# A change to a kernel

A Trainium2 kernel in raw Bass. Each change is traced through the code before it is run; then its result is given, and at the end why.

## The inputs

From the reference program:

~~~python
kernel_name = 'mk_seq_preln_d1_jaxref_r8_a25073'
_drawn_inputs = setup_inputs
def setup_inputs(seed: int=0):
    np.random.seed(seed)
    _w = jnp.asarray
    def _L0_attn_setup():
        import jax, jax.numpy as jnp
        import numpy as np
        N_HEADS = 16
        N_KV_HEADS = 4
        HEAD_DIM = 128
        D_MODEL = 256
        SINK = 4
        WINDOW = 32
        B, T = (2, 256)
        def _sink_window_mask(t: int) -> jnp.ndarray:
            pos = jnp.arange(t)
            q = pos[:, None]
            k = pos[None, :]
            return (k <= q) & ((k < SINK) | (k >= q - WINDOW + 1))
        def _masked_softmax(scores: jnp.ndarray, mask: jnp.ndarray) -> jnp.ndarray:
            floor = jnp.finfo(scores.dtype).min
            ms = jnp.where(mask, scores, floor)
            row_max = jnp.max(ms, axis=-1, keepdims=True)
            row_max = jnp.where(jnp.isfinite(row_max), row_max, jnp.zeros_like(row_max))
            ex = jnp.exp(ms - row_max) * mask.astype(scores.dtype)
            denom = jnp.maximum(jnp.sum(ex, axis=-1, keepdims=True), 1e-09)
            return ex / denom
        key = jax.random.key(seed)
        k0, k1, k2, k3, k4 = jax.random.split(key, 5)
        s = 1.0 / np.sqrt(D_MODEL)
        return {'x': jax.random.normal(k0, (B, T, D_MODEL), dtype=jnp.float32), 'wq': jax.random.normal(k1, (N_HEADS * HEAD_DIM, D_MODEL), dtype=jnp.float32) * s, 'wk': jax.random.normal(k2, (N_KV_HEADS * HEAD_DIM, D_MODEL), dtype=jnp.float32) * s, 'wv': jax.random.normal(k3, (N_KV_HEADS * HEAD_DIM, D_MODEL), dtype=jnp.float32) * s, 'wo': jax.random.normal(k4, (D_MODEL, N_HEADS * HEAD_DIM), dtype=jnp.float32) * s}
    _L0_attn_in = _L0_attn_setup()
    def _L0_ffn_setup():
        import jax, jax.numpy as jnp
        import numpy as np
        QMAX = 127.0
        QMIN = -128.0
        key = jax.random.key(seed)
        k1, k2, k3 = jax.random.split(key, 3)
        B, N, D, O = (4, 512, 256, 256)
        x = jax.random.normal(k1, (B, N, D), dtype=jnp.float32)
        weight = jax.random.normal(k2, (O, D), dtype=jnp.float32)
        bias = jax.random.normal(k3, (O,), dtype=jnp.float32)
        return {'x': x, 'weight': weight, 'bias': bias}
    _L0_ffn_in = _L0_ffn_setup()
    _d = {'L0_attn_x': _L0_attn_in['x'], 'L0_attn_wq': _L0_attn_in['wq'], 'L0_attn_wk': _L0_attn_in['wk'], 'L0_attn_wv': _L0_attn_in['wv'], 'L0_attn_wo': _L0_attn_in['wo'], 'L0_ffn_weight': _L0_ffn_in['weight'], 'L0_ffn_bias': _L0_ffn_in['bias']}
    _x0 = _d['L0_attn_x']
    _d['L0_attn_x'] = jax.random.normal(jax.random.fold_in(jax.random.key(seed), 1), (16, 256, 256), dtype=_x0.dtype)
    del _x0
    return _d
def setup_inputs(seed=0):
    import zlib
    import numpy as np
    out = dict(_drawn_inputs(seed))
    spreads = {}
    factors = {}
    for name, (base, spread) in spreads.items():
        noise = np.random.default_rng([zlib.crc32(name.encode()), seed]).standard_normal(out[name].shape)
        drawn = base * np.exp(spread * noise) if base else spread * noise
        out[name] = jnp.asarray(drawn.astype(out[name].dtype))
    for name, factor in factors.items():
        out[name] = (out[name] * factor).astype(out[name].dtype)
    return out
~~~

## The kernel

This version passes the check below. Parts that the changes do not touch are left out, as marked.

~~~python
from contextlib import ExitStack
import concourse.bass as bass
from concourse import mybir
F32 = mybir.dt.float32
F16 = mybir.dt.float16
BF16 = mybir.dt.bfloat16
I32 = mybir.dt.int32
ALU = mybir.AluOpType
ACT = mybir.ActivationFunctionType
AX = mybir.AxisListType
B, T, D = 16, 256, 256
H, KV, HD = 16, 4, 128
NT = 9
STEP, WIN, KEYS = 28, 32, 64
P_UP = 32768.0
MAGIC = 12582912.0
NU = B * KV
FIRST = 7
CHUNKS = [(0, 8), (8, 9)]
PAIRS = [(0, 0), (0, 1), (1, 0)]
BANK_Q = (0, 1)
BANK_S = (2, 3)
BANK_PT = 2
BANK_F = 3
BANK_O = (4, 5)
BANK_KV = 6
BANK_OUT = 7
KV_TILE = ((0, 0), (1, 0), (1, 1), (0, 1))
def q0_of(s):
    return 0 if s == 0 else STEP * s + 4
def output_pieces(j):
    out = []
    for s in range(NT):
        c0, c1 = max(q0_of(s), 128 * j), min(q0_of(s + 1), 128 * j + 128)
        if c0 < c1:
            out.append((s, c0, c1))
    return out
def build(nc, x_d, wq_d, wk_d, wv_d, wo_d, wf_d, bias_d, mask_d, idh_d, idb_d, idf_d, out_d):
    with ExitStack() as ctx:
        def sb(name, shape, dt):
            return ctx.enter_context(nc.sbuf_tensor(name, shape, dt))
        def sem(name):
            return ctx.enter_context(nc.semaphore(name))
        X = sb("X", [128, 2 * B, D], F32)
        WqT = sb("WqT", [128, 2, 2, H * HD], F16)
        WkT = sb("WkT", [128, 2, 2, KV * HD], F16)
        WvT = sb("WvT", [128, 2, 2, KV * HD], F16)
        WoT = sb("WoT", [128, H, 2, D], F16)
        WfT = sb("WfT", [128, 2, D], BF16)
        wsrow = sb("wsrow", [128, D], F32)
        brow = sb("brow", [128, D], F32)
        mask = sb("mask", [128, NT, KEYS], F32)
        idh = sb("idh", [128, 128], F16)
        idb = sb("idb", [128, 128], BF16)
        idf = sb("idf", [128, 128], F32)
        big = sb("big", [128, KV, 1024], F32)
        pool16 = sb("pool16", [128, 8192], F16)
        wo32 = pool16[:, :].bitcast(F32).rearrange("p (g n) -> p g n", g=KV)
        small = sb("small", [128, 2, 1024], F32)
# ... lines 60 to 62 left out
        ones = sb("ones", [128, 128], F32)
        small_ones = sb("small_ones", [128, 128], F32)
        diag = sb("diag", [128, 2, 128], F32)
        am = sb("am", [128, 10], F32)
        up = sb("up", [128, 7], F32)
        dn = sb("dn", [128, 7], F32)
        esc = sb("esc", [128, KV], F32)
        osc = sb("osc", [128, 1], F32)
        ft = sb("ft", [128, 8], F32)
        cst = sb("cst", [128, 4], F32)
        st = sb("st", [128, 2, 2, 6], F32)
        mv = sb("mv", [128, 2, 2, 2], F32)
        rs = sb("rs", [128, 2, 2, 2], F32)
        xn = sb("xn", [128, 2, D], F32)
        xhl = sb("xhl", [128, 2, 2, D], F16)
        xT = sb("xT", [128, 2, 2, 2, T], F16)
        Qs = sb("Qs", [128, 2, 2, NT * 128], F16)
        Kw = sb("Kw", [128, 2, KV, 2, 8, KEYS], F16)
        Vn = sb("Vn", [128, 2, 2, 512], F16)
        VW0 = sb("VW0", [128, 8, 2, 512], F16)
        VW = [VW0[:, :, :, :],
              big[:, :, :].rearrange("p g n -> p (g n)").bitcast(F16).rearrange("p (w l n) -> p w l n", w=8, l=2)]
        Sm = sb("Sm", [128, 2, NT, KEYS], F32)
        mx = sb("mx", [128, 2, NT], F32)
        sm = sb("sm", [128, 2, NT], F32)
        sg = sb("sg", [128, 2, NT], F32)
        rr = sb("rr", [128, 2, NT], F32)
        E = sb("E", [128, 2, NT, KEYS], F32)
        Pn = small[:, :, 0:NT * KEYS].rearrange("p u (s k) -> p u s k", k=KEYS)
        PP = sb("PP", [128, 2, NT, 2, KEYS], F16)
        PT = sb("PT", [128, 2, 1024], F16)
        OT = pool16[:, 0:4096].rearrange("p (u l h t) -> p u l h t", u=2, l=2, h=4)
# ... lines 95 to 104 left out
        kept = nc.dram_tensor("values", (2, T, 2, 512), F16).ap()
        ps = ctx.enter_context(nc.psum_tensor("ps", [128, 8, 512], F32))
        banks = [ps[:, i, :] for i in range(8)]
        def half(i, dt):
            return banks[i].bitcast(dt)
        ld_x = [sem(f"ld_x{b}") for b in range(B)]
        ld_q = [sem(f"ld_q{g}") for g in range(KV)]
# ... lines 112 to 118 left out
        wf_ps = sem("wf_ps")
        xt_ps, k_ps, v_ps, q_ps = sem("xt_ps"), sem("k_ps"), sem("v_ps"), sem("q_ps")
        s_ps, pt_ps, o_ps, out_ps = sem("s_ps"), sem("pt_ps"), sem("o_ps"), sem("out_ps")
        ft_ps, fm_ps = sem("ft_ps"), sem("fm_ps")
        out_last_ps = [[sem(f"out_last_ps{g}{t}") for t in range(2)] for g in range(KV)]
        ln_h = sem("ln_h")
        k_h, v_h, q_h, expd = sem("k_h"), sem("v_h"), sem("q_h"), sem("expd")
        p_h, o_h = sem("p_h"), sem("o_h")
        f_t = sem("f_t")
        cst_ok, ln_st, ln_xn, xt_ok = sem("cst_ok"), sem("ln_st"), sem("ln_xn"), sem("xt_ok")
        osc_ok, esc_ok = sem("osc_ok"), sem("esc_ok")
        k_l, v_l, q_l = sem("k_l"), sem("v_l"), sem("q_l")
        s_m, s_mx, p_r = sem("s_m"), sem("s_mx"), sem("p_r")
        pt_ok, o_l = sem("pt_ok"), sem("o_l")
        f_x2, f_st, f_xn, f_s, f_xr, f_xq = (sem("f_x2"), sem("f_st"), sem("f_xn"), sem("f_s"),
                                             sem("f_xr"), sem("f_xq"))
        f_y, f_z, wf_s = sem("f_y"), sem("f_z"), sem("wf_s")
        z_ok, ld_z = sem("z_ok"), sem("ld_z")
        ln_rs, ln_l, s_d, p_n, p_l = (sem("ln_rs"), sem("ln_l"), sem("s_d"),
                                            sem("p_n"), sem("p_l"))
        f_d, f_n, f_pk = sem("f_d"), sem("f_n"), sem("f_pk")
        f_rs, f_o, f_xb = sem("f_rs"), sem("f_o"), sem("f_xb")
        TILES = ["k", "v"] + [f"q{g}" for g in range(KV)] + [f"o{g}" for g in range(KV)]
        SCALES = {"q0": 0, "q1": 1, "q2": 2, "q3": 3, "k": 4, "v": 5, "o": 6}
        SUMS_ORDER = ("k", "q0", "v", "q1", "q2", "q3", "o")
        SCALE_OPS = 3
# ... lines 145 to 149 left out
        def w_tile(name):
            if name[0] == "o":
                return wo32[:, int(name[1]), :].rearrange("p (h d) -> p h d", h=4)
            if name[0] == "q":
                return big[:, int(name[1]), :].rearrange("p (k r) -> p k r", k=2)
            return small[:, "kv".index(name), :].rearrange("p (k r) -> p k r", k=2)
        def w_loaded(name):
            return {"k": ld_k, "v": ld_v}.get(name) or (ld_o if name[0] == "o" else ld_q)[int(name[1])]
        def w_views(name, j):
            if name[0] == "o":
                h0 = 4 * int(name[1])
                dst = [WoT[:, h0:h0 + 4, l, :] for l in range(2)]
                js = slice(0, 4) if j is None else slice(2 * j, 2 * j + 2)
                return w_tile(name)[:, js, :], dst[0][:, js, :], dst[1][:, js, :], 6
            wt, at = {"k": (WkT, 0), "v": (WvT, 0)}.get(name) or (WqT, 512 * int(name[1]))
            n0, n1 = (0, 512) if j is None else (256 * j, 256 * j + 256)
            return (w_tile(name)[:, :, n0:n1], wt[:, :, 0, at + n0:at + n1], wt[:, :, 1, at + n0:at + n1], SCALES[name])
        def all_sums(name):
            return banks[BANK_OUT if name == "o" else BANK_O[1]][:, SCALES[name]:SCALES[name] + 1]
        x_v = x_d.rearrange("b (t p) d -> b p t d", p=128)
        out_v = out_d.rearrange("b (t p) d -> b p t d", p=128)
        wk_v = wk_d.rearrange("(k p) r -> p k r", p=128)
        wv_v = wv_d.rearrange("(k p) r -> p k r", p=128)
        wq_v = wq_d.rearrange("(k p) (g r) -> g p k r", p=128, g=KV)
        wo_v = wo_d.rearrange("(g h p) d -> g p h d", p=128, g=KV)
        b_v = bass.AP(bias_d.tensor, bias_d.offset, [[0, 128], [1, D]])
        def q_views(p, f):
            src = bass.AP(ps, 512 * BANK_Q[f], [[4096, 128], [256, 2], [STEP, NT], [1, 32]])
            dst = [bass.AP(Qs, ((p * 2 + l) * NT * 128) + 64 * f, [[4 * NT * 128, 128], [32, 2], [128, NT], [1, 32]])
                   for l in range(2)]
            return src, dst
        def k_bank(b, f):
            return BANK_F if (b, f) == (0, 0) else BANK_KV
        def k_views(b, f):
            src = bass.AP(ps, 512 * k_bank(b, f), [[4096, 128], [256, 2], [STEP, 8], [1, KEYS - 4]])
            snk = bass.AP(ps, 512 * k_bank(b, f), [[4096, 128], [256, 2], [0, 8], [1, 4]])
            return src, snk, [Kw[:, b % 2, 2 * f:2 * f + 2, l] for l in range(2)]
        def v_bank(b, t):
            return {(0, 1): BANK_OUT, (1, 1): BANK_F}.get((b, t), BANK_KV)
        def o_bank(u, j):
            return (BANK_Q if u in (NU - 3, NU - 1) else BANK_O)[j]
        def o_view(u, j):
            return banks[o_bank(u, j)][:, :].rearrange("p (h q) -> p h q", h=4), slice(128 * j, 128 * j + 128)
        def out_view(b, t):
            if b == B - 1:
                return banks[(BANK_OUT, BANK_F)[t]][:, 0:256]
            return banks[BANK_OUT][:, t * 256:t * 256 + 256]
        def xq_view(b, t):
            bank = {B - 2: BANK_PT, B - 1: (BANK_KV, BANK_O[0])[t]}.get(b, BANK_F)
            return half(bank, BF16)[:, 0:512].rearrange("p (k t) -> p k t", k=2)[:, :, t * 128:t * 128 + 128]
        def fm_view(b, t):
            bank = {B - 3: BANK_O[0], B - 2: BANK_PT, B - 1: (BANK_KV, BANK_O[0])[t]}.get(b, BANK_F)
            return banks[bank][:, t * 256:t * 256 + 256]
        def pt_bank(u):
            return BANK_KV if u in (NU - 4, NU - 3, NU - 1) else BANK_PT
        def at(lag, t):
            return (t - lag) // KV if t >= lag and (t - lag) % KV == 0 and (t - lag) // KV < B else None
        block = ctx.enter_context(nc.Block())
        @block.sync
        def _(sp):
            def load_x(b):
                sp.dma_start(X[:, 2 * b:2 * b + 2, :], x_v[b]).then_inc(ld_x[b], 16)
            def v_windows(b):
# ... lines 213 to 227 left out
                for i in range(2):
                    for ls, row in ((slice(0, 2), 0), (slice(0, 1), 64)):
# ... lines 230 to 233 left out
                        sp.dma_start(to[row:row + 4], sinks).then_inc(vw[i][p], 16)
                        sp.dma_start(to[row + 4:row + KEYS], keys).then_inc(vw[i][p], 16)
            def store(b):
                p = b % 2
                sp.wait_ge(f_o, 2 * b + 2 if b < B - 3 else B - 3 + b + 1)
                sp.dma_start(out_v[b], yo[:, p]).then_inc(out[p], 16)
            load_x(0)
            sp.dma_start(w_tile("k"), wk_v).then_inc(ld_k, 16)
            sp.dma_start(idh[:, :], idh_d).then_inc(ld_idh, 16)
            sp.dma_start(w_tile("q0"), wq_v[0]).then_inc(ld_q[0], 16)
            sp.dma_start(w_tile("v"), wv_v).then_inc(ld_v, 16)
# ... lines 245 to 274 left out
        def _(pe):
            def scale_sums(name):
                if name == "k":
                    pe.wait_ge(cst_ok, 3)
                else:
                    pe.wait_ge(w_s[SUMS_ORDER[SUMS_ORDER.index(name) - 1]], 1)
                if name == "o":
                    pe.wait_ge(v_l, 2)
                n = KV if name == "o" else 1
                pe.wait_ge(w_am[name], n)
                for c in range(SCALES[name], SCALES[name] + n):
                    a = pe.matmul(all_sums(name), small_ones[:, :], am[:, c:c + 1], start=(c == SCALES[name]), stop=(c == SCALES[name] + n - 1))
                a.then_inc(w_all[name], 1)
            def x_transpose(b):
# ... lines 289 to 292 left out
                for k in range(2):
                    for l in range(2):
                        for t in range(2):
                            a = pe.transpose(v[:, k, l, t * 128:t * 128 + 128], xhl[:, t, l, k * 128:k * 128 + 128], idh[:, :])
                a.then_inc(xt_ps, 1)
            def k_fill(b, f):
                if b == 0:
                    pe.wait_ge(w_l["k"], f + 1)
                for j in range(2):
                    g = 2 * f + j
                    n = 0
                    for k in range(2):
                        for wl, xl in PAIRS:
                            n += 1
                            a = pe.matmul(banks[k_bank(b, f)][:, j * 256:j * 256 + 256], WkT[:, k, wl, g * 128:g * 128 + 128],
                                          xT[:, b % 2, k, xl, :], start=(n == 1), stop=(n == 6))
                a.then_inc(k_ps, 1)
            def v_fill(b, t):
                if b == 0:
                    pe.wait_ge(w_l["v"], 2)
                n = 0
                for k in range(2):
                    for xl, wl in PAIRS:
                        n += 1
                        a = pe.matmul(banks[v_bank(b, t)][:, :], xT[:, b % 2, k, xl, t * 128:t * 128 + 128], WvT[:, k, wl, :],
                                      start=(n == 1), stop=(n == 6))
                a.then_inc(v_ps, 1)
            def q_fill(u, f):
                b, g = divmod(u, KV)
                if u:
                    pe.wait_ge(q_l, 2 * (u - 1) + f + 1)
                if b == 0:
                    pe.wait_ge(w_l[f"q{g}"], f + 1)
                if f == 0 and g == 0:
                    pe.wait_ge(xt_ok, b + 1)
                if f == 0 and u == 10:
                    pe.wait_ge(wf_s, 14)
                for j in range(2):
                    h = 4 * g + 2 * f + j
                    n = 0
                    for k in range(2):
                        for wl, xl in PAIRS:
                            n += 1
                            a = pe.matmul(banks[BANK_Q[f]][:, j * 256:j * 256 + 256], WqT[:, k, wl, h * 128:h * 128 + 128],
                                          xT[:, b % 2, k, xl, :], start=(n == 1), stop=(n == 6))
                a.then_inc(q_ps, 1)
            def scores(u):
                b, g = divmod(u, KV)
                p = u % 2
                pe.wait_ge(q_l, 2 * u + 2)
                if g in (0, 2):
                    pe.wait_ge(k_l, 2 * b + g // 2 + 1)
                for c, (s0, s1) in enumerate(CHUNKS):
                    if u >= NU - 2:
                        pe.wait_ge(pt_ok, NU - 4)
                        pe.wait_ge(s_m, u)
                        if c == 1 and u == NU - 2:
                            f_free(u - 1)
                    elif c == 0 and u > 1:
                        pe.wait_ge(pt_ok, u - 1)
                    elif u == 1:
                        pe.wait_ge(s_m, 1)
                    if c == 1 and u == 0:
                        pe.wait_ge(k_l, 1)
                    if c == 1 and 0 < u < NU - 2:
                        f_free(u - 1)
                    for s in range(s0, s1):
                        w = max(s - 1, 0)
                        for n, (ql, kl) in enumerate(PAIRS):
                            a = pe.matmul(banks[BANK_S[c]][:, (s - s0) * KEYS:(s - s0 + 1) * KEYS],
                                          Qs[:, p, ql, s * 128:s * 128 + 128], Kw[:, b % 2, g, kl, w, :],
                                          start=(n == 0), stop=(n == 2))
                    a.then_inc(s_ps, 1)
            def f_free(t):
                b, g = divmod(t, KV)
                if t == 1:
                    pe.wait_ge(xt_ok, 2)
                elif t == 2:
                    pe.wait_ge(v_l, 4)
                elif t == 8:
                    pe.wait_ge(wf_s, 13)
                elif g == 3 and b + 2 < B:
                    pe.wait_ge(xt_ok, b + 3)
                elif at(9, t) is not None:
                    pe.wait_ge(f_t, at(9, t) + 1)
                elif at(10, t) is not None and t < NU - 2:
                    pe.wait_ge(f_y, 2 * at(10, t) + 2)
            def kv_fill(t):
                b, g = divmod(t, KV)
                if g == 0:
                    pe.wait_ge(xt_ok, b + 2)
                pe.wait_ge(k_l if g < 2 else v_l, 2 * b + (2, 3, 3, 4)[g])
                kind, n = KV_TILE[g]
                (v_fill if kind else k_fill)(b + 1, n)
            def p_transpose(u):
                p = u % 2
                pe.wait_ge(p_l, u + 1)
                if u == NU - 4:
                    pe.wait_ge(k_l, 2 * B)
                elif u == NU - 3:
                    pe.wait_ge(pt_ok, u)
                elif u == NU - 1:
                    pe.wait_ge(pt_ok, u - 1)
                else:
                    pe.wait_ge(s_m, u + 2)
                v = half(pt_bank(u), F16).rearrange("p (h q) -> p h q", h=4)
                for s in reversed(range(NT)):
                    a = pe.transpose(v[:, :, STEP * s:STEP * s + 32], PP[:, p, s].rearrange("p l k -> p (l k)"), idh[:, :])
                a.then_inc(pt_ps, 1)
            def pv(u, j):
                b, g = divmod(u, KV)
                if j == 0:
                    pe.wait_ge(pt_ok, u + 1)
                    if g == 0 and b < 2:
                        pe.wait_ge(z_ok, 1) if b == 0 else pe.wait_ge(ld_z, 16)
                if g == 0:
                    pe.wait_ge(vw[j][b % 2], 64 * (b // 2 + 1))
                if u == NU - 3:
                    pe.wait_ge(q_l, 2 * (NU - 1) + j + 1)
                elif u > NU - 3:
                    pe.wait_ge(o_l, 2 * u + j - 3)
                    if u == NU - 2 and j == 0:
                        pe.wait_ge(f_y, 2 * (B - 2))
                elif u:
                    pe.wait_ge(o_l, 2 * u + j - 1)
                elif j == 1:
                    pe.wait_ge(w_s["q3"], 1)
                for s, c0, c1 in output_pieces(j):
                    w = max(s - 1, 0)
                    o = banks[o_bank(u, j)][:, :].rearrange("p (h q) -> p h q", h=4)[:, :, c0 - 128 * j:c1 - 128 * j]
                    pt = PT[:, u % 2].rearrange("p (h q) -> p h q", h=4)[:, :, c0:c1]
                    pe.matmul(o, VW[b % 2][:, w, 0, g * 128:g * 128 + 128], pt, start=True, stop=False)
                    a = pe.matmul(o, VW[b % 2][:, w, 1, g * 128:g * 128 + 128], pt, start=False, stop=True)
                a.then_inc(o_ps, 1)
            def out_proj(u, heads=range(4)):
# ... lines 428 to 434 left out
                for h in heads:
                    for t in range(2):
                        for n, (ol, wl) in enumerate(PAIRS):
                            first = g == 0 and h == 0 and t == 0 and n == 0
                            end = h == 3 and t == 1 and n == 2
                            a = pe.matmul(out_view(b, t), OT[:, p, ol, h, t * 128:t * 128 + 128],
                                          WoT[:, 4 * g + h, wl, :], start=first, stop=(end and g == KV - 1),
                                          skip_group_check=True)
                if heads[-1] == 3:
                    a.then_inc(out_ps, 1)
# ... lines 445 to 478 left out
            def ffn_last_t(t):
                pe.wait_ge(f_xq, B + t)
                if t == 0:
                    pe.wait_ge(pt_ok, NU)
                else:
                    pe.wait_ge(o_l, 2 * (NU - 1))
                for k in range(2):
                    a = pe.transpose(xq_view(B - 1, t)[:, k, :], xq[:, t, k * 128:k * 128 + 128], idb[:, :])
                a.then_inc(ft_ps, 1)
            def ffn_last_mm(t):
                pe.wait_ge(f_t, B + t)
                for k in range(2):
                    a = pe.matmul(fm_view(B - 1, t), xqT[:, k, t * 128:t * 128 + 128], WfT[:, k, :], start=(k == 0), stop=(k == 1))
                a.then_inc(fm_ps, 1)
            def ffn_weights():
                v = half(BANK_F, BF16)[:, 0:512].rearrange("p (k o) -> p k o", k=2)
                pe.wait_ge(wf_s, 12)
                pe.wait_ge(ld_idb, 16)
                pe.wait_ge(s_m, 9)
                for k in range(2):
                    for t in range(2):
                        a = pe.transpose(v[:, k, t * 128:t * 128 + 128], wfi[:, t, k * 128:k * 128 + 128], idb[:, :])
                a.then_inc(wf_ps, 1)
                pe.wait_ge(q_l, 2 * 9 + 1)
                pe.matmul(banks[0][:, 0:256], ones[:, :], diag[:, :, :].rearrange("p t o -> p (t o)"),
                          start=True, stop=True).then_inc(wf_ps, 1)
            pe.wait_ge(cst_ok, 3)
            for _ in range(13):
                pe.matmul(banks[BANK_S[0]][:, 0:128], small_ones[:, :], small_ones[:, :], start=True, stop=True)
            scale_sums("k")
            for _ in range(8):
                pe.matmul(banks[BANK_S[0]][:, 0:128], small_ones[:, :], small_ones[:, :], start=True, stop=True)
            pe.wait_ge(ld_idh, 16)
            x_transpose(0)
            scale_sums("q0")
            scale_sums("v")
            pe.wait_ge(xt_ok, 1)
            k_fill(0, 0)
            scale_sums("q1")
            q_fill(0, 0)
            q_fill(0, 1)
# ... lines 520 to 653 left out
        def _(act):
            def weight_squares(name):
                act.wait_ge(w_loaded(name), 16)
                src, hi, _, _ = w_views(name, None)
                n, c = ("o", SCALES["o"] + int(name[1])) if name[0] == "o" else (name, SCALES[name])
                act.activation(hi, src, ACT.Square, accum_out=am[:, c:c + 1]).then_inc(w_am[n], 1)
            def weight_high(name, js=(0, 1)):
                whole = len(js) == 2
                act.wait_ge(w_s["o" if name[0] == "o" else name], SCALE_OPS)
                src, hi, _, c = w_views(name, None if whole else js[0])
                act.activation(hi, src, ACT.Copy, scale=up[:, c:c + 1]).then_inc(w_h[name], len(js))
            def ln_split(b):
                act.wait_ge(ln_xn, 2 * b + 2)
                if b:
                    act.wait_ge(xt_ps, b)
                act.activation(xhl[:, :, 0, :], xn[:, :, :], ACT.Copy).then_inc(ln_h, 1)
            def k_high(b, f):
                src, snk, dst = k_views(b, f)
                act.wait_ge(k_ps, 2 * b + f + 1)
                act.activation(dst[0][:, :, :, 4:KEYS], src, ACT.Copy)
                act.activation(dst[0][:, :, :, 0:4], snk, ACT.Copy).then_inc(k_h, 1)
            def v_high(b, t):
                act.wait_ge(v_ps, 2 * b + t + 1)
                if b and t == 0:
                    act.wait_ge(vd[(b - 1) % 2], 32 * ((b - 1) // 2 + 1))
                act.activation(Vn[:, t, 0, :], banks[v_bank(b, t)][:, :], ACT.Copy).then_inc(v_h, 1)
            def q_high(u, f):
                src, dst = q_views(u % 2, f)
                act.wait_ge(q_ps, 2 * u + f + 1)
                act.activation(dst[0], src, ACT.Copy).then_inc(q_h, 1)
            def exps(u):
                p = u % 2
                act.wait_ge(s_d, u + 1)
                if u < KV:
                    act.wait_ge(esc_ok, u + 1)
                act.activation(E[:, p], Sm[:, p], ACT.Exp, scale=esc[:, u % KV:u % KV + 1]).then_inc(expd, 1)
            def x_evac(b):
                act.wait_ge(xt_ps, b + 1)
                act.activation(xT[:, b % 2].rearrange("p k l t -> p (k l t)"),
                               half(BANK_F, F16), ACT.Copy).then_inc(xt_ok, 1)
            def pt_evac(u):
                act.wait_ge(pt_ps, u + 1)
                act.activation(PT[:, u % 2], half(pt_bank(u), F16), ACT.Copy).then_inc(pt_ok, 1)
            def ffn_t_evac(b):
                act.wait_ge(ft_ps, b + 1)
                if b:
                    act.wait_ge(fm_ps, b)
                src = bass.AP(ps, 512 * (BANK_PT if b == B - 2 else BANK_F), [[4096, 128], [1, 256]]).bitcast(BF16)
                act.activation(xqT[:, :, :], src.rearrange("p (k t) -> p k t", k=2), ACT.Copy).then_inc(f_t, 1)
            def ffn_last_t_evac(t):
                act.wait_ge(ft_ps, B + t)
                if t == 0:
                    act.wait_ge(fm_ps, B - 1)
                act.activation(xqT[:, :, t * 128:t * 128 + 128], xq_view(B - 1, t), ACT.Copy).then_inc(f_t, 1)
            def ffn_centre():
                act.wait_ge(f_st, 4 * (B - 1))
                for t in range(2):
                    act.activation(xn2[:, t, :], X[:, 2 * (B - 2) + t, :], ACT.Identity, bias=mv2[:, t, 0:1], scale=-1.0).then_inc(f_d, 1)
            def ffn_scaled():
                act.wait_ge(f_rs, 2 * (B - 1))
                act.wait_ge(f_d, 2)
                for t in range(2):
                    act.activation(xr[:, t, :], xn2[:, t, :], ACT.Copy, scale=rs2[:, t, 0:1]).then_inc(f_n, 1)
            def last_centre(t):
                act.wait_ge(f_st, 4 * (B - 1) + 2 * t + 2)
                act.wait_ge(f_n, 2)
                act.activation(xn2[:, t, :], X[:, 2 * (B - 1) + t, :], ACT.Identity, bias=mv2[:, t, 0:1], scale=-1.0).then_inc(f_d, 1)
            def last_scaled(t):
                act.wait_ge(f_rs, 2 * (B + t))
                act.wait_ge(f_d, 3 + t)
                act.wait_ge(f_xq, B - 1)
                act.activation(xr[:, t, :], xn2[:, t, :], ACT.Copy, scale=rs2[:, t, 0:1]).then_inc(f_n, 1)
            def p_high(u):
                p = u % 2
                act.wait_ge(p_n, u + 1)
                if u > 1:
                    act.wait_ge(pt_ps, u - 1)
                act.activation(PP[:, p, :, 0, :], Pn[:, p], ACT.Copy).then_inc(p_h, 1)
            def o_high(u, j):
                src, cols = o_view(u, j)
# ... lines 734 to 739 left out
                elif j == 0 and u > 1:
                    act.wait_ge(out_ps, u - 1)
                act.activation(OT[:, u % 2, 0, :, cols], src, ACT.Copy, scale=1.0 / P_UP).then_inc(o_h, 1)
            weight_squares("k")
            ln_split(0)
# ... lines 745 to 883 left out
        def _(dve):
            def ln_stats(b):
                p = b % 2
                dve.wait_ge(ld_x[b], 16)
                for t in range(2):
                    dve.bn_stats(st[:, p, t, :], X[:, 2 * b + t, :]).then_inc(ln_st, 1)
                    dve.wait_ge(ln_st, 4 * b + 2 * t + 1)
                    dve.bn_aggr(mv[:, p, t, :], st[:, p, t, :]).then_inc(ln_st, 1)
            def ln_norm(b):
                p = b % 2
                dve.wait_ge(ln_rs, 2 * b + 2)
                if b:
                    dve.wait_ge(ln_l, b)
                for t in range(2):
                    dve.tensor_scalar(xn[:, t, :], X[:, 2 * b + t, :], mv[:, p, t, 0:1], rs[:, p, t, 0:1],
                                      ALU.subtract, ALU.mult).then_inc(ln_xn, 1)
            def k_low(b, f):
                src, snk, dst = k_views(b, f)
                dve.wait_ge(k_h, 2 * b + f + 1)
                dve.tensor_tensor(dst[1][:, :, :, 4:KEYS], src, dst[0][:, :, :, 4:KEYS], ALU.subtract)
                dve.tensor_tensor(dst[1][:, :, :, 0:4], snk, dst[0][:, :, :, 0:4], ALU.subtract).then_inc(k_l, 1)
            def v_low(b, t):
                dve.wait_ge(v_h, 2 * b + t + 1)
                dve.tensor_tensor(Vn[:, t, 1, :], banks[v_bank(b, t)][:, :], Vn[:, t, 0, :], ALU.subtract).then_inc(v_l, 1)
            def q_low(u, f):
                src, dst = q_views(u % 2, f)
                dve.wait_ge(q_h, 2 * u + f + 1)
                dve.tensor_tensor(dst[1], src, dst[0], ALU.subtract).then_inc(q_l, 1)
            def s_mask(u):
                p = u % 2
                dve.wait_ge(s_ps, 2 * u + 2)
                if u == 0:
                    dve.wait_ge(ld_mask, 16)
                both = bass.AP(ps, 512 * BANK_S[0], [[4096, 128], [KEYS, NT], [1, KEYS]])
                dve.tensor_tensor(Sm[:, p], both, mask[:, :, :], ALU.add).then_inc(s_m, 1)
            def s_peak(u):
                p = u % 2
                dve.wait_ge(s_m, u + 1)
                dve.tensor_reduce(mx[:, p, :], Sm[:, p], AX.X, ALU.max).then_inc(s_mx, 1)
            def probs(u):
                p = u % 2
                dve.wait_ge(expd, u + 1)
                dve.tensor_reduce(sm[:, p, :], E[:, p], AX.X, ALU.add).then_inc(p_r, 1)
                dve.wait_ge(p_r, 3 * u + 1)
                dve.tensor_scalar(sg[:, p, :], sm[:, p, :], 1e-9, 1.0 / P_UP, ALU.max, ALU.mult).then_inc(p_r, 1)
                dve.wait_ge(p_r, 3 * u + 2)
                dve.reciprocal(rr[:, p, :], sg[:, p, :]).then_inc(p_r, 1)
            def o_low(u, j):
                src, cols = o_view(u, j)
                dve.wait_ge(o_h, 2 * u + j + 1)
                dve.scalar_tensor_tensor(OT[:, u % 2, 1, :, cols], src, 1.0 / P_UP, OT[:, u % 2, 0, :, cols],
                                         ALU.mult, ALU.subtract).then_inc(o_l, 1)
            def ffn_residual(b):
                x2 = X[:, 2 * b:2 * b + 2, :]
                dve.wait_ge(out_ps, KV * b + 4)
                if b == 0:
                    dve.wait_ge(osc_ok, 1)
                dve.scalar_tensor_tensor(x2, banks[BANK_OUT][:, :].rearrange("p (t d) -> p t d", t=2), osc[:, 0:1],
                                         x2, ALU.mult, ALU.add).then_inc(f_x2, 1)
            def ffn_stats(b):
                dve.wait_ge(f_x2, b + 1)
                for t in range(2):
                    dve.bn_stats(st2[:, t, :], X[:, 2 * b + t, :]).then_inc(f_st, 1)
                    dve.wait_ge(f_st, 4 * b + 2 * t + 1)
                    dve.bn_aggr(mv2[:, t, :], st2[:, t, :]).then_inc(f_st, 1)
            def ffn_norm(b):
                dve.wait_ge(f_rs, 2 * b + 2)
                for t in range(2):
                    dve.tensor_scalar(xn2[:, t, :], X[:, 2 * b + t, :], mv2[:, t, 0:1], rs2[:, t, 0:1],
                                      ALU.subtract, ALU.mult).then_inc(f_xn, 1)
            def ffn_peak(b):
                dve.wait_ge(f_xn, 2 * b + 2)
                dve.tensor_reduce(fx[b % 2][:, 0:2], xn2[:, :, :], AX.X, ALU.max, apply_absolute_value=True).then_inc(f_s, 1)
                dve.wait_ge(f_s, 3 * b + 1)
                dve.tensor_scalar(fx[b % 2][:, 2:4], fx[b % 2][:, 0:2], 1.0 / 127.0, 1e-12, ALU.mult, ALU.max).then_inc(f_s, 1)
                dve.wait_ge(f_s, 3 * b + 2)
                dve.reciprocal(fx[b % 2][:, 4:6], fx[b % 2][:, 2:4]).then_inc(f_s, 1)
            def ffn_scale(b):
                dve.wait_ge(f_s, 3 * b + 3)
                for t in range(2):
                    dve.tensor_scalar(xr[:, t, :], xn2[:, t, :], fx[b % 2][:, 4 + t:5 + t], MAGIC, ALU.mult, ALU.add).then_inc(f_xr, 1)
            def ffn_round(b):
                dve.wait_ge(f_xr, 2 * b + 2)
                if b:
                    dve.wait_ge(ft_ps, b)
                dve.tensor_scalar(xq[:, :, :], xr[:, :, :], MAGIC, 127.0, ALU.subtract, ALU.min).then_inc(f_xq, 1)
            def ffn_out(b):
                dve.wait_ge(fm_ps, b + 1)
                if b:
                    dve.wait_ge(f_o, 2 * b - 1)
                for t in range(2):
                    dve.scalar_tensor_tensor(y[:, t, :], fm_view(b, t), fx[b % 2][:, 2 + t:3 + t],
                                             wsrow[:, :], ALU.mult, ALU.mult).then_inc(f_y, 1)
            def last_residual(t):
                x2 = X[:, 2 * (B - 1) + t, :]
                dve.wait_ge(out_last_ps[KV - 1][t], 1)
                dve.scalar_tensor_tensor(x2, out_view(B - 1, t), osc[:, 0:1], x2, ALU.mult, ALU.add).then_inc(f_x2, 1)
            def last_stats(t):
                dve.wait_ge(f_x2, B + t)
                dve.bn_stats(st2[:, t, :], X[:, 2 * (B - 1) + t, :]).then_inc(f_st, 1)
                dve.wait_ge(f_st, 4 * (B - 1) + 2 * t + 1)
                dve.bn_aggr(mv2[:, t, :], st2[:, t, :]).then_inc(f_st, 1)
            def ffn_turned_peak():
                dve.wait_ge(f_d, 2)
                dve.tensor_reduce(fx[B % 2][:, 0:2], xn2[:, :, :], AX.X, ALU.max, apply_absolute_value=True).then_inc(f_s, 1)
            def ffn_turned_steps():
                f, n = fx[B % 2], 3 * (B - 2)
                dve.wait_ge(f_s, n + 1)
                dve.wait_ge(f_rs, 2 * (B - 1))
                dve.tensor_tensor(f[:, 0:2], f[:, 0:2], rs2[:, :, 0], ALU.mult).then_inc(f_s, 1)
                dve.wait_ge(f_s, n + 2)
                dve.tensor_scalar(f[:, 2:4], f[:, 0:2], -1.0 / 127.0, -1e-12, ALU.mult, ALU.min).then_inc(f_s, 1)
                dve.wait_ge(f_s, n + 3)
                dve.reciprocal(f[:, 4:6], f[:, 2:4]).then_inc(f_s, 1)
            def ffn_turned_scale():
                dve.wait_ge(f_s, 3 * (B - 2) + 4)
                dve.wait_ge(f_n, 2)
                for t in range(2):
                    dve.tensor_scalar(xr[:, t, :], xr[:, t, :], fx[B % 2][:, 4 + t:5 + t], MAGIC, ALU.mult, ALU.add).then_inc(f_xr, 1)
            def last_peak(t):
                dve.wait_ge(f_d, 3 + t)
                dve.tensor_reduce(fx[(B - 1) % 2][:, t:t + 1], xn2[:, t, :], AX.X, ALU.max, apply_absolute_value=True).then_inc(f_pk, 1)
            def last_step(t):
                f, n = fx[(B - 1) % 2], 3 * (B - 2) + 4 + 3 * t
# ... lines 1008 to 1014 left out
            def last_scale(t):
                dve.wait_ge(f_s, 3 * (B - 2) + 4 + 3 * (t + 1))
                dve.wait_ge(f_n, 3 + t)
                dve.tensor_scalar(xr[:, t, :], xr[:, t, :], fx[(B - 1) % 2][:, 4 + t:5 + t], MAGIC, ALU.mult, ALU.add).then_inc(f_xr, 1)
            def last_round(t):
                dve.wait_ge(f_xr, 2 * (B - 1) + t + 1)
                dve.wait_ge(ft_ps, B - 1)
                dve.tensor_scalar(xq[:, t, :], xr[:, t, :], MAGIC, 127.0, ALU.subtract, ALU.min).then_inc(f_xq, 1)
            def last_product(t):
                dve.wait_ge(fm_ps, B + t)
                dve.wait_ge(f_xq, B + t)
                dve.scalar_tensor_tensor(xr[:, t, :], fm_view(B - 1, t), fx[(B - 1) % 2][:, 2 + t:3 + t],
                                         wsrow[:, :], ALU.mult, ALU.mult).then_inc(f_y, 1)
            def last_sum(t):
                dve.wait_ge(f_y, 2 * (B - 1) + t + 1)
                dve.wait_ge(f_xb, 3 + t)
                dve.tensor_tensor(yo[:, (B - 1) % 2, t, :], yo[:, (B - 1) % 2, t, :], xr[:, t, :], ALU.subtract).then_inc(f_z, 1)
            def scale(name):
                c = SCALES[name]
# ... lines 1034 to 1041 left out
            def out_scale():
                dve.wait_ge(w_s["v"], 2)
                dve.wait_ge(w_s["o"], 2)
                dve.tensor_tensor(osc[:, :], dn[:, 5:6], dn[:, 6:7], ALU.mult).then_inc(osc_ok, 1)
            def exp_scale(g):
                dve.wait_ge(w_s[f"q{g}"], 2)
                dve.tensor_scalar(esc[:, g:g + 1], dn[:, g:g + 1], dn[:, 4:5], 1.0 / (HD ** 0.5), ALU.mult, ALU.mult).then_inc(esc_ok, 1)
            def weight_low(name, js=(0, 1)):
                whole = len(js) == 2
                src, hi, lo, c = w_views(name, None if whole else js[0])
                dve.wait_ge(w_h[name], js[-1] + 1)
                dve.scalar_tensor_tensor(lo, src, up[:, c:c + 1], hi, ALU.mult, ALU.subtract).then_inc(w_l[name], len(js))
            def x_evac(b):
                dve.wait_ge(xt_ps, b + 1)
                dve.tensor_copy(xT[:, b % 2].rearrange("p k l t -> p (k l t)"), half(BANK_F, F16)).then_inc(xt_ok, 1)
            def ffn_weight_scale():
                f = ft
                dve.wait_ge(ld_wf, 16)
                dve.tensor_reduce(f[:, 2:4], wf[:, :, :], AX.X, ALU.max, apply_absolute_value=True).then_inc(wf_s, 1)
                dve.wait_ge(wf_s, 1)
                dve.tensor_scalar(f[:, 2:4], f[:, 2:4], 1e-8, None, ALU.max).then_inc(wf_s, 1)
# ... lines 1063 to 1072 left out
            def ffn_weight_round():
# ... lines 1074 to 1080 left out
                dve.wait_ge(wf_s, 11)
                dve.tensor_scalar(wfi[:, :, :], wfr[:, :, :], MAGIC, 127.0, ALU.subtract, ALU.min).then_inc(wf_s, 1)
            def ffn_weights():
                dve.wait_ge(wf_ps, 1)
                dve.tensor_copy(WfT[:, :, :], half(BANK_F, BF16)[:, 0:512].rearrange("p (k o) -> p k o", k=2)).then_inc(wf_s, 1)
                dve.wait_ge(wf_ps, 2)
                dve.tensor_copy(wsrow[:, :], banks[0][:, 0:256]).then_inc(wf_s, 1)
            dve.memset(cst[:, 0:2], 1e-5).then_inc(cst_ok, 1)
            dve.memset(cst[:, 2:4], -0.5).then_inc(cst_ok, 1)
            dve.memset(small_ones[:, :], 2.0 ** -10).then_inc(cst_ok, 1)
            dve.memset(ones[:, :], 1.0).then_inc(cst_ok, 1)
            dve.memset(VW[0][64:128, :, 1, :].bitcast(F32), 0.0).then_inc(z_ok, 1)
# ... lines 1093 to 1267 left out
        def _(pool):
            def ln_rstd(b):
                p = b % 2
                pool.wait_ge(ln_st, 4 * b + 4)
                pool.tensor_tensor(rs[:, p, :, 1], mv[:, p, :, 1], cst[:, 0:2], ALU.add).then_inc(ln_rs, 1)
                pool.wait_ge(ln_rs, 2 * b + 1)
                pool.tensor_tensor(rs[:, p, :, 0], rs[:, p, :, 1], cst[:, 2:4], ALU.pow).then_inc(ln_rs, 1)
            def ln_low(b):
                pool.wait_ge(ln_h, b + 1)
                pool.tensor_tensor(xhl[:, :, 1, :], xn[:, :, :], xhl[:, :, 0, :], ALU.subtract).then_inc(ln_l, 1)
            def f_rstd(b):
                pool.wait_ge(f_st, 4 * b + 4)
                pool.tensor_tensor(rs2[:, :, 1], mv2[:, :, 1], cst[:, 0:2], ALU.add).then_inc(f_rs, 1)
                pool.wait_ge(f_rs, 2 * b + 1)
                pool.tensor_tensor(rs2[:, :, 0], rs2[:, :, 1], cst[:, 2:4], ALU.pow).then_inc(f_rs, 1)
            def s_shift(u):
                p = u % 2
                pool.wait_ge(s_mx, u + 1)
                pool.tensor_tensor(Sm[:, p], Sm[:, p], mx[:, p, :].unsqueeze(2).to_broadcast([128, NT, KEYS]),
                                   ALU.subtract).then_inc(s_d, 1)
            def p_norm(u):
                p = u % 2
                pool.wait_ge(p_r, 3 * u + 3)
                if u > 1:
                    pool.wait_ge(p_l, u - 1)
                else:
                    pool.wait_ge(w_l["kv"[u]], 2)
                pool.tensor_tensor(Pn[:, p], E[:, p], rr[:, p, :].unsqueeze(2).to_broadcast([128, NT, KEYS]),
                                   ALU.mult).then_inc(p_n, 1)
            def p_low(u):
                p = u % 2
                pool.wait_ge(p_h, u + 1)
                pool.tensor_tensor(PP[:, p, :, 1, :], Pn[:, p], PP[:, p, :, 0, :], ALU.subtract).then_inc(p_l, 1)
            def add_bias(b, to):
                pool.wait_ge(ld_b, 16)
                if b > 1:
                    pool.wait_ge(out[b % 2], 16 * (b // 2))
                return pool.tensor_tensor(yo[:, b % 2], to, brow[:, :].unsqueeze(1).to_broadcast([128, 2, D]), ALU.add)
            def ffn_store(b):
                pool.wait_ge(f_y, 2 * b + 2)
                add_bias(b, y[:, :, :]).then_inc(f_o, 1)
                pool.wait_ge(f_o, 2 * b + 1)
                pool.tensor_tensor(yo[:, b % 2], yo[:, b % 2], X[:, 2 * b:2 * b + 2, :], ALU.add).then_inc(f_o, 1)
            def add_product(b):
                pool.wait_ge(f_xb, b - (B - 3) + 1)
                pool.wait_ge(f_y, 2 * b + 2)
                pool.tensor_tensor(yo[:, b % 2], yo[:, b % 2], y[:, :, :],
                                   ALU.subtract if b == B - 2 else ALU.add).then_inc(f_o, 1)
            def residual_bias(b):
                pool.wait_ge(f_x2, b + 1)
                add_bias(b, X[:, 2 * b:2 * b + 2, :]).then_inc(f_xb, 1)
            def last_bias(t):
                pool.wait_ge(ld_b, 16)
                pool.wait_ge(f_x2, B + t)
                pool.wait_ge(out[(B - 1) % 2], 16 * ((B - 1) // 2))
                pool.tensor_tensor(yo[:, (B - 1) % 2, t, :], X[:, 2 * (B - 1) + t, :], brow[:, :], ALU.add).then_inc(f_xb, 1)
            def last_rstd(t):
                pool.wait_ge(f_st, 4 * (B - 1) + 2 * t + 2)
                pool.wait_ge(f_n, 2)
                pool.tensor_tensor(rs2[:, t:t + 1, 1], mv2[:, t:t + 1, 1], cst[:, 0:1], ALU.add).then_inc(f_rs, 1)
                pool.wait_ge(f_rs, 2 * (B - 1 + t) + 1)
                pool.tensor_tensor(rs2[:, t:t + 1, 0], rs2[:, t:t + 1, 1], cst[:, 2:3], ALU.pow).then_inc(f_rs, 1)
# ... lines 1330 to 1384 left out
            f_rstd(B - 2)
            add_product(B - 3)
            residual_bias(B - 2)
            last_bias(0)
            last_rstd(0)
            last_bias(1)
            last_rstd(1)
            add_product(B - 2)
def constants(np):
    m = np.full((128, NT, KEYS), -1.0e38, np.float32)
    for s in range(NT):
        k0 = STEP * max(s - 1, 0)
        for i in range(32):
            q = STEP * s + i
            keys = list(range(4)) + list(range(k0, k0 + 60))
            for c, k in enumerate(keys):
                if k <= q and (c < 4 or (k >= 4 and k >= q - WIN + 1)):
                    m[i::32, s, c] = 0.0
    eye = np.eye(128, dtype=np.float32)
    return m, eye
_INS = ["L0_attn_x", "L0_attn_wq", "L0_attn_wk", "L0_attn_wv", "L0_attn_wo", "L0_ffn_weight", "L0_ffn_bias"]
def kernel(**inputs):
    import numpy as np
    import concourse.bacc as bacc
    from concourse.bass_utils import run_bass_kernel_spmd as run
    nc = bacc.Bacc("TRN2", target_bir_lowering=False, num_devices=1)
    arrays, args = {}, []
    mask, eye = constants(np)
    given = [(n, np.ascontiguousarray(inputs[n].T if n.startswith("L0_attn_w") else inputs[n]), mybir.dt.float32) for n in _INS]
    half_eye = np.eye(128, dtype=np.float16)
    bf = mybir.dt.np(mybir.dt.bfloat16)
    given += [("mask", mask, F32), ("idh", half_eye, F16), ("idb", np.eye(128, dtype=bf), BF16), ("idf", eye, F32)]
    for name, a, dt in given:
        arrays[f"in_{name}"] = a
        args.append(nc.dram_tensor(f"in_{name}", a.shape, dt, kind="ExternalInput").ap())
    args.append(nc.dram_tensor("out_0", (B, T, D), F32, kind="ExternalOutput").ap())
    build(nc, *args)
    r = run(nc, [arrays], core_ids=[0])
    return r.results[0]["out_0"]
~~~

## The check

Each version is built for the chip and then run in the instruction-level simulator with its race detector on. The run must end, and the outputs must be finite and agree with the reference within bounds. A version can fail by a data race, a semaphore race, a deadlock, NaN or inf, wrong values, a read of memory that it has not written, or a refusal by the build. The simulator fills memory that was never written with NaN and refuses most reads of bytes that still belong to an earlier tile.

## Change 1, to the kernel above

~~~diff
--- before.py
+++ after.py
@@ -28,6 +28,8 @@
 KV_TILE = ((0, 0), (1, 0), (1, 1), (0, 1))
 def q0_of(s):
     return 0 if s == 0 else STEP * s + 4
+def step_rows(s):
+    return 4 * (q0_of(s + 1) - q0_of(s))
 def output_pieces(j):
     out = []
     for s in range(NT):
@@ -76,7 +78,7 @@
         xn = sb("xn", [128, 2, D], F32)
         xhl = sb("xhl", [128, 2, 2, D], F16)
         xT = sb("xT", [128, 2, 2, 2, T], F16)
-        Qs = sb("Qs", [128, 2, 2, NT * 128], F16)
+        Qs = sb("Qs", [128, 2, 2, 4 * T], F16)
         Kw = sb("Kw", [128, 2, KV, 2, 8, KEYS], F16)
         Vn = sb("Vn", [128, 2, 2, 512], F16)
         VW0 = sb("VW0", [128, 8, 2, 512], F16)
@@ -128,6 +130,7 @@
         cst_ok, ln_st, ln_xn, xt_ok = sem("cst_ok"), sem("ln_st"), sem("ln_xn"), sem("xt_ok")
         osc_ok, esc_ok = sem("osc_ok"), sem("esc_ok")
         k_l, v_l, q_l = sem("k_l"), sem("v_l"), sem("q_l")
+        qs_h, qs_l = sem("qs_h"), sem("qs_l")
         s_m, s_mx, p_r = sem("s_m"), sem("s_mx"), sem("p_r")
         pt_ok, o_l = sem("pt_ok"), sem("o_l")
         f_x2, f_st, f_xn, f_s, f_xr, f_xq = (sem("f_x2"), sem("f_st"), sem("f_xn"), sem("f_s"),
@@ -174,10 +177,13 @@
         wo_v = wo_d.rearrange("(g h p) d -> g p h d", p=128, g=KV)
         b_v = bass.AP(bias_d.tensor, bias_d.offset, [[0, 128], [1, D]])
         def q_views(p, f):
-            src = bass.AP(ps, 512 * BANK_Q[f], [[4096, 128], [256, 2], [STEP, NT], [1, 32]])
-            dst = [bass.AP(Qs, ((p * 2 + l) * NT * 128) + 64 * f, [[4 * NT * 128, 128], [32, 2], [128, NT], [1, 32]])
+            src = bass.AP(ps, 512 * BANK_Q[f] + 32, [[4096, 128], [256, 2], [STEP, NT - 1], [1, STEP]])
+            dst = [bass.AP(Qs, (p * 2 + l) * 4 * T + 128 + 2 * STEP * f, [[16 * T, 128], [STEP, 2], [4 * STEP, NT - 1], [1, STEP]])
                    for l in range(2)]
             return src, dst
+        def q_first_views(p):
+            src = bass.AP(ps, 512 * BANK_Q[0], [[4096, 128], [256, 4], [1, 32]])
+            return src, [Qs[:, p, l, 0:128].rearrange("p (h q) -> p h q", h=4) for l in range(2)]
         def k_bank(b, f):
             return BANK_F if (b, f) == (0, 0) else BANK_KV
         def k_views(b, f):
@@ -321,6 +327,7 @@
                 b, g = divmod(u, KV)
                 if u:
                     pe.wait_ge(q_l, 2 * (u - 1) + f + 1)
+                    pe.wait_ge(qs_l, u)
                 if b == 0:
                     pe.wait_ge(w_l[f"q{g}"], f + 1)
                 if f == 0 and g == 0:
@@ -340,6 +347,7 @@
                 b, g = divmod(u, KV)
                 p = u % 2
                 pe.wait_ge(q_l, 2 * u + 2)
+                pe.wait_ge(qs_l, u + 1)
                 if g in (0, 2):
                     pe.wait_ge(k_l, 2 * b + g // 2 + 1)
                 for c, (s0, s1) in enumerate(CHUNKS):
@@ -358,9 +366,10 @@
                         f_free(u - 1)
                     for s in range(s0, s1):
                         w = max(s - 1, 0)
+                        rows = step_rows(s)
                         for n, (ql, kl) in enumerate(PAIRS):
-                            a = pe.matmul(banks[BANK_S[c]][:, (s - s0) * KEYS:(s - s0 + 1) * KEYS],
-                                          Qs[:, p, ql, s * 128:s * 128 + 128], Kw[:, b % 2, g, kl, w, :],
+                            a = pe.matmul(banks[BANK_S[c]][0:rows, (s - s0) * KEYS:(s - s0 + 1) * KEYS],
+                                          Qs[:, p, ql, 4 * q0_of(s):4 * q0_of(s) + rows], Kw[:, b % 2, g, kl, w, :],
                                           start=(n == 0), stop=(n == 2))
                     a.then_inc(s_ps, 1)
             def f_free(t):
@@ -396,8 +405,10 @@
                 else:
                     pe.wait_ge(s_m, u + 2)
                 v = half(pt_bank(u), F16).rearrange("p (h q) -> p h q", h=4)
-                for s in reversed(range(NT)):
-                    a = pe.transpose(v[:, :, STEP * s:STEP * s + 32], PP[:, p, s].rearrange("p l k -> p (l k)"), idh[:, :])
+                for s in range(NT):
+                    rows = step_rows(s)
+                    a = pe.transpose(v[:, :, q0_of(s):q0_of(s + 1)], PP[0:rows, p, s].rearrange("p l k -> p (l k)"),
+                                     idh[0:rows, 0:rows])
                 a.then_inc(pt_ps, 1)
             def pv(u, j):
                 b, g = divmod(u, KV)
@@ -409,6 +420,7 @@
                     pe.wait_ge(vw[j][b % 2], 64 * (b // 2 + 1))
                 if u == NU - 3:
                     pe.wait_ge(q_l, 2 * (NU - 1) + j + 1)
+                    pe.wait_ge(qs_l, NU)
                 elif u > NU - 3:
                     pe.wait_ge(o_l, 2 * u + j - 3)
                     if u == NU - 2 and j == 0:
@@ -500,11 +512,12 @@
                         a = pe.transpose(v[:, k, t * 128:t * 128 + 128], wfi[:, t, k * 128:k * 128 + 128], idb[:, :])
                 a.then_inc(wf_ps, 1)
                 pe.wait_ge(q_l, 2 * 9 + 1)
+                pe.wait_ge(qs_l, 10)
                 pe.matmul(banks[0][:, 0:256], ones[:, :], diag[:, :, :].rearrange("p t o -> p (t o)"),
                           start=True, stop=True).then_inc(wf_ps, 1)
             pe.wait_ge(cst_ok, 3)
-            for _ in range(13):
-                pe.matmul(banks[BANK_S[0]][:, 0:128], small_ones[:, :], small_ones[:, :], start=True, stop=True)
+            for i in range(13):
+                pe.matmul(banks[BANK_S[0]][:, i % 4 * 128:i % 4 * 128 + 128], small_ones[:, :], small_ones[:, :], start=True, stop=True)
             scale_sums("k")
             for _ in range(8):
                 pe.matmul(banks[BANK_S[0]][:, 0:128], small_ones[:, :], small_ones[:, :], start=True, stop=True)
@@ -681,6 +694,9 @@
                 src, dst = q_views(u % 2, f)
                 act.wait_ge(q_ps, 2 * u + f + 1)
                 act.activation(dst[0], src, ACT.Copy).then_inc(q_h, 1)
+                if f:
+                    src, dst = q_first_views(u % 2)
+                    act.activation(dst[0], src, ACT.Copy).then_inc(qs_h, 1)
             def exps(u):
                 p = u % 2
                 act.wait_ge(s_d, u + 1)
@@ -909,6 +925,10 @@
                 src, dst = q_views(u % 2, f)
                 dve.wait_ge(q_h, 2 * u + f + 1)
                 dve.tensor_tensor(dst[1], src, dst[0], ALU.subtract).then_inc(q_l, 1)
+                if f:
+                    src, dst = q_first_views(u % 2)
+                    dve.wait_ge(qs_h, u + 1)
+                    dve.tensor_tensor(dst[1], src, dst[0], ALU.subtract).then_inc(qs_l, 1)
             def s_mask(u):
                 p = u % 2
                 dve.wait_ge(s_ps, 2 * u + 2)
@@ -1394,12 +1414,13 @@
     m = np.full((128, NT, KEYS), -1.0e38, np.float32)
     for s in range(NT):
         k0 = STEP * max(s - 1, 0)
-        for i in range(32):
-            q = STEP * s + i
+        n = step_rows(s) // 4
+        for i in range(n):
+            q = q0_of(s) + i
             keys = list(range(4)) + list(range(k0, k0 + 60))
             for c, k in enumerate(keys):
                 if k <= q and (c < 4 or (k >= 4 and k >= q - WIN + 1)):
-                    m[i::32, s, c] = 0.0
+                    m[i:4 * n:n, s, c] = 0.0
     eye = np.eye(128, dtype=np.float32)
     return m, eye
 _INS = ["L0_attn_x", "L0_attn_wq", "L0_attn_wk", "L0_attn_wv", "L0_attn_wo", "L0_ffn_weight", "L0_ffn_bias"]
~~~

### Trace

1. The hunks, in order.
- `step_rows(s)`: new helper.
- `Qs`: last dim 1152 becomes 1024.
- New semaphores `qs_h`, `qs_l`.
- `q_views`: steps 1 to 8 only, 28 queries each. New `q_first_views`: step 0, banks 0 and 1 in one access.
- `q_fill`, `scores`, `pv` (u = NU-3), `ffn_weights`: added waits on `qs_l`.
- `scores`: outputs on partitions `0:rows` of banks 2, 3.
- `p_transpose`: forward order, `rows` partitions, `idh[0:rows, 0:rows]`.
- Warm-up matmuls cover all four quarters of bank 2.
- `q_high`, `q_low`: one extra instruction when f = 1.
- `constants`: mask for the new rows.

2. Helper values. `q0_of` gives 0, 32, 60, 88, ..., 228 (s = 8), 256 (s = 9). So rows are 128 for s = 0 and 112 for s = 1..8; 128 + 8·112 = 1024 = 4·T.

3. `Qs` addressing. Row length 2·2·1024 = 4096 = 16·T, matching `[16 * T, 128]`. For f, head j, step s', query i the destination is 128 + 56f + 28j + 112s' + i; the largest is 128 + 56 + 28 + 784 + 27 = 1023. Step s starts at 128 + 112(s−1) = 4·q0_of(s): s = 1 gives 128, s = 8 gives 912. Source column 32 + 256j + 28s' + i, largest 511, inside the bank. `q_first_views` steps 256 four times from bank 0: heads 0, 1 in bank 0 and heads 2, 3 in bank 1, into columns 0:128. All 1024 columns are written.

4. Do ScalarE and VectorE meet in bank 1? For f = 1, `q_high` issues the main copy with `.then_inc(q_h, 1)`, then a second activation reading banks 0 and 1 with `.then_inc(qs_h, 1)`. `q_low(u, 1)` starts after `dve.wait_ge(q_h, 2 * u + f + 1)` = 2u+2 and reads bank 1, columns 32..255 and 288..511, all partitions. That value arrives when the first activation completes. The second activation, next in ScalarE's queue, needs no further wait and reads bank 1 columns 0:32 and 256:288. For u = 0: q_h = 2 releases both at once. The VectorE instruction does not wait on `qs_h`; only the one after it does. The Trainium skill, PSUM — Partial Sum Buffer, states that two different engines on one bank and quadrant collide, read against read included, and at disjoint columns. Nothing orders this pair, for any u from 0 to 63.

5. The same in bank 0. `q_low(u, 0)` waits q_h ≥ 2u+1 and reads bank 0. The new activation reads bank 0 columns 0:32, 256:288 after only `q_ps` ≥ 2u+2, with no wait on `q_l`. `q_fill(u, 1)` waits `q_l` ≥ 2(u−1)+2 = 2u, which covers unit u−1 only. So `q_low(u, 0)` is also unordered with the new read: a second pair.

6. TensorE overwriting banks 0, 1. `q_fill(u, f)` waits `qs_l` ≥ u, raised by the last reader of unit u−1, which itself waited `qs_h`. `pv(61, j)` waits `qs_l` ≥ 64, `ffn_weights` waits ≥ 10, covering u = 9; `q_fill(10, 0)` waits `wf_s` 14. `pv(63, j)` waits `o_l` ≥ 123 + j, after `pv(61)`. These writes are covered. Whether `qs_l` ≥ 10 or ≥ 64 can be met depends on the main sequences, which are left out.

7. Is the new activation's data ready? `act.wait_ge(q_ps, 2 * u + f + 1)` = 2u+2 counts both fills. Its destination, `Qs[:, p, 0, 0:128]`, was last read by `scores(u-2)`, which is not waited on directly; its place before `q_fill(u, ·)` in TensorE's sequence is in omitted lines. `scores(u)` waits `qs_l` ≥ u+1 before reading.

8. What `s_mask` reads. `both` spans 128 partitions and 9·64 = 576 columns from bank 2: all of bank 2 and columns 0:64 of bank 3. `scores` now writes 128 partitions for s = 0 and 112 otherwise. Who wrote partitions 112:128? Bank 2: warm-up i % 4 = 0..3 writes columns 0:512 on all partitions, value 128·2⁻²⁰. Bank 3: `k_bank(0, 0)` is `BANK_F`, and `k_fill(0, 0)` writes both 256-column halves on 128 partitions before `scores(0)`. At u = 0 nothing unwritten is read.

9. Stale rows on later trips. Bank 2 also receives the F16 transposes (`BANK_PT` = 2); bank 3 receives F16 `x_transpose`, BF16 transposes and fp32 products. Partitions 112:128 then hold pairs of 16-bit values read as fp32. A NaN needs bits 30..23 all set: for an F16 upper half that needs exponent 31, itself inf or NaN. Largest P is about 32768, finite in F16, exponent 30, giving at most about 2¹¹³ ≈ 1e34 as fp32. Adding −1e38 stays finite; the shift, exp (≤ 1), sum ≥ 1 and normalisation stay finite. BF16 halves are integers up to 127. These rows are dropped by `PP[0:rows, p, s]`. No NaN follows from the printed lines; whether the simulator accepts a read of bytes last written under another view rests on one tensor `ps`, under whose name all of them were written.

10. `p_transpose`. Input [rows, 128], output [128, 4, 28] or [128, 4, 32]: 112 or 128 columns. The PSUM page's warning on 2-byte transposes asks for runs of even length from a 4-byte boundary: starts 0, 32, 60, ..., 228 plus 256h are even, lengths 32 and 28 are even. The ranges are disjoint and cover 0..255, so the order no longer matters. For s = 1..8 row 28h + i lands at head h, query q0_of(s) + i; for s = 0 it is row 32h + i.

11. Mask. `m[i:4 * n:n, s, c]` sets rows i, i+n, i+2n, i+3n. For s = 1: k0 = 0, keys 0..59, queries 32..59, window start ≥ 1. For s = 8: k0 = 196, keys 196..255, queries 228..255, window start 197. For s = 0: queries 0..31. Every window fits.

12. Accumulation. Each step's three matmuls run start, add, add before the next start; 112 partitions touch four quadrants. The warm-up groups are single matmuls. No open group is cleared.

13. Partly left out: `x_transpose`, `o_high`, `out_proj`, the FFN helpers and the main sequences; nothing above rests on them.

14. Weighing. Indexing, mask and first reads hold (steps 3, 8, 10, 11). The stale rows stay finite by step 9, so NaN is only a remote possibility. The fault present on every schedule is the missing order between ScalarE's `q_first_views` read and VectorE's `q_low` reads in banks 1 and 0, first at u = 0, ahead of `scores(0)` and `s_mask(0)`. Both accesses are reads, so the forecast depends on the detector treating a bank conflict as the hardware does. The forecast is a data race in the form of a PSUM bank conflict.

Verdict before the run: it fails with a data race (chance of passing: 17 in 100).

### Result

The version failed with a data race.

~~~text
PsumBankConflict: PSUM bank conflict (core 0): Activation READ(ps) and the earlier DVE READ(ps) both use PSUM bank 0, partitions 0-31, and nothing orders them: the earlier instruction is DVE instruction #37 and engine Activation is only synchronized with DVE instructions through #33.
Prior Instruction I-10631 : DVE TensorTensor wait:S[q_h]>=1 out=[dt.float16@Qs_set+1152:[[4096, 128], [28, 2], [112, 8], [1, 28]]] in=[dt.float32@ps_set+32:[[4096, 128], [256, 2], [1, 224]], dt.float16@Qs_set+128:[[4096, 128], [28, 2], [112, 8], [1, 28]]] op=AluOpType.subtract  update:S[q_l]++1
Current Instruction I-9134 : ACT Activation out=[dt.float16@Qs_set:[[4096, 128], [1, 128]]] in=[dt.float32@ps_set:[[4096, 128], [256, 4], [1, 32]], 0, 1, 0] func=ActivationFunctionType.Copy  update:S[qs_h]++1
~~~

## Trying a fix

Step 5 found this pair, step 4 its bank 1 twin: I-10631 is `q_low(0, 0)` (DVE #37), I-9134 the `qs_h` copy, synchronized through #33 only. Per-bank first copies, counted last in `q_h` and `q_l`, cure both without new waits.

~~~diff
--- before.py
+++ after.py
@@ -131,5 +131,4 @@
         osc_ok, esc_ok = sem("osc_ok"), sem("esc_ok")
         k_l, v_l, q_l = sem("k_l"), sem("v_l"), sem("q_l")
-        qs_h, qs_l = sem("qs_h"), sem("qs_l")
         s_m, s_mx, p_r = sem("s_m"), sem("s_mx"), sem("p_r")
         pt_ok, o_l = sem("pt_ok"), sem("o_l")
@@ -182,7 +181,7 @@
                    for l in range(2)]
             return src, dst
-        def q_first_views(p):
-            src = bass.AP(ps, 512 * BANK_Q[0], [[4096, 128], [256, 4], [1, 32]])
-            return src, [Qs[:, p, l, 0:128].rearrange("p (h q) -> p h q", h=4) for l in range(2)]
+        def q_first_views(p, f):
+            src = bass.AP(ps, 512 * BANK_Q[f], [[4096, 128], [256, 2], [1, 32]])
+            return src, [Qs[:, p, l, 64 * f:64 * f + 64].rearrange("p (h q) -> p h q", h=2) for l in range(2)]
         def k_bank(b, f):
             return BANK_F if (b, f) == (0, 0) else BANK_KV
@@ -328,5 +327,4 @@
                 if u:
                     pe.wait_ge(q_l, 2 * (u - 1) + f + 1)
-                    pe.wait_ge(qs_l, u)
                 if b == 0:
                     pe.wait_ge(w_l[f"q{g}"], f + 1)
@@ -348,5 +346,4 @@
                 p = u % 2
                 pe.wait_ge(q_l, 2 * u + 2)
-                pe.wait_ge(qs_l, u + 1)
                 if g in (0, 2):
                     pe.wait_ge(k_l, 2 * b + g // 2 + 1)
@@ -421,5 +418,4 @@
                 if u == NU - 3:
                     pe.wait_ge(q_l, 2 * (NU - 1) + j + 1)
-                    pe.wait_ge(qs_l, NU)
                 elif u > NU - 3:
                     pe.wait_ge(o_l, 2 * u + j - 3)
@@ -513,5 +509,4 @@
                 a.then_inc(wf_ps, 1)
                 pe.wait_ge(q_l, 2 * 9 + 1)
-                pe.wait_ge(qs_l, 10)
                 pe.matmul(banks[0][:, 0:256], ones[:, :], diag[:, :, :].rearrange("p t o -> p (t o)"),
                           start=True, stop=True).then_inc(wf_ps, 1)
@@ -694,8 +689,7 @@
                 src, dst = q_views(u % 2, f)
                 act.wait_ge(q_ps, 2 * u + f + 1)
+                act.activation(dst[0], src, ACT.Copy)
+                src, dst = q_first_views(u % 2, f)
                 act.activation(dst[0], src, ACT.Copy).then_inc(q_h, 1)
-                if f:
-                    src, dst = q_first_views(u % 2)
-                    act.activation(dst[0], src, ACT.Copy).then_inc(qs_h, 1)
             def exps(u):
                 p = u % 2
@@ -925,9 +919,7 @@
                 src, dst = q_views(u % 2, f)
                 dve.wait_ge(q_h, 2 * u + f + 1)
+                dve.tensor_tensor(dst[1], src, dst[0], ALU.subtract)
+                src, dst = q_first_views(u % 2, f)
                 dve.tensor_tensor(dst[1], src, dst[0], ALU.subtract).then_inc(q_l, 1)
-                if f:
-                    src, dst = q_first_views(u % 2)
-                    dve.wait_ge(qs_h, u + 1)
-                    dve.tensor_tensor(dst[1], src, dst[0], ALU.subtract).then_inc(qs_l, 1)
             def s_mask(u):
                 p = u % 2
~~~

Both ScalarE reads of a bank now precede its `q_h` count, and both VectorE reads precede its `q_l` count, as `k_high` and `k_low` already do. The totals stay 2u + f + 1, so the older `q_l` waits suffice and no new wait can deadlock. Columns 64f to 64f + 63 hold the two first-step heads. The remaining risk is a hidden fault, mainly in the stale score rows 112 to 127 or the shortened transposes; a pass is expected. Chance of passing: 86 in 100.

The patched version passed the check.

The run confirms that the bank 0 conflict is gone, and no second fault showed; the patched version was not run on a chip. The bank 1 pair had no message of its own, and the same hunks order both banks, so the runs do not show that pair by itself. The patch cures the fault by completion counts. It gives up the single four-head access and `qs_h`, `qs_l`, and adds one ScalarE and one VectorE instruction per unit. The packed `Qs` layout stays.

## Why change 1 failed

The rule comes from the Trainium skill, PSUM — Partial Sum Buffer: two engines that access one bank and quadrant at the same time collide, read against read and at disjoint columns too.

Before the change `q_high` read each Q bank once per unit, before raising the `q_h` value that released VectorE's read of that bank. Change 1 added a ScalarE read of both banks after those values, with no wait for VectorE's reads. By that page, a chip would raise `PSUM_COLLISION` and could return wrong reads whenever the two accesses overlap (not run).

The trace in hindsight. Step 5 named the reported pair. Step 4's bank 1 pair is not in the message; the patched version orders it too, because the first-step read of each bank now comes before that bank's `q_h` count. Two sentences are false, though the verdict does not rest on them. Step 4 says that `q_h` = 2 releases both instructions, but the second activation does not wait on `q_h`; it only follows the first in ScalarE's queue. Step 13 says that nothing rests on the omitted parts, but steps 6 and 7 each leave a point to them. The result settles step 14's doubt: the detector counts a read against a read as a bank conflict. The patched version keeps the packed layout, mask, warm-up and stale rows of steps 3 and 8 to 11, and replaces only the four-head view of step 3 by one view per bank; those parts hold in the simulator. The patched version drops step 6's `qs_l` waits, so its question whether they can be met falls away. The order that step 7 left to omitted sequences is still not shown in the printed lines; for it there are the passes of the version before the change and of the patched version, and for step 9's question about the simulator the pass of the patched version.

To carry over. When a change adds an access to a PSUM bank that another engine also accesses, list every bank and quadrant the new access pattern spans. Then find the semaphore wait, or the chain of waits, that orders it against each other engine's access to the same bank and quadrant, reads and disjoint columns included.
